# A change to a kernel

A Trainium2 kernel in raw Bass. Each change is traced through the code before it is run; then its result is given, and at the end why.

## The inputs

From the reference program:

~~~python
kernel_name = 'mk_adaln_d1_jaxref_r8_dee7d3'
~~~

The reference program's inputs, by name, type and shape:

~~~text
L0_attn_hidden_states: float32 [16, 256, 256]
L0_attn_wq_a: float32 [192, 256]
L0_attn_q_norm_w: float32 [192]
L0_attn_wq_b: float32 [3072, 192]
L0_attn_wkv_a: float32 [128, 256]
L0_attn_kv_norm_w: float32 [64]
L0_attn_wkv_b: float32 [4096, 64]
L0_attn_wo: float32 [256, 2048]
L0_ffn_router_weight: float32 [256]
L0_ffn_router_bias: float32 [1]
L0_ffn_w1: float32 [256, 1024]
L0_ffn_b1: float32 [1024]
L0_ffn_w2: float32 [1024, 256]
L0_ffn_b2: float32 [256]
L0_c: float32 [16, 256]
L0_wmod: float32 [256, 1536]
~~~

## The kernel

This version passes the check below. Parts that the changes do not touch are left out, as marked.

~~~python
from contextlib import ExitStack
import numpy as np
import concourse.bass as bass
from concourse import mybir
F32 = mybir.dt.float32
F32R = mybir.dt.float32r
ACT = mybir.ActivationFunctionType
ALU = mybir.AluOpType
P = 128
B, S, D = 16, 256, 256
NH, QL, KL, DR, DN, DV = 16, 192, 64, 64, 128, 128
DFF = 1024
NT = S // P
KD = D // P
NP = NH // 2
NG = NP // 4
# ... lines 17 to 19 left out
NF = DFF // P
# ... lines 21 to 28 left out
def adaln_layer(nc, x, q_norm_w, router_w, router_b, w1, b1, w2, b2, wmod, c_cols, wa_cols, wqn_rows, wqp_cols, wkv_rows,
                wo_cols, kw_both, ident_in, mask_in, rope_rows, rope_tokens, out):
    mod_rows = nc.dram_tensor("mod_rows", (B, 4 * D), F32, kind="Internal").ap()
    with ExitStack() as ctx:
# ... lines 33 to 36 left out
        banks = ctx.enter_context(nc.psum_tensor("bank", [P, 8, 512], F32))
        bank = [banks[:, i, :] for i in range(8)]
        x_sb = sb("x_sb", [P, B * NT * D])
        ident = sb("ident", [P, P])
# ... lines 41 to 56 left out
        act_hi = sb("act_hi", [P, NF * S], F32R, t_ctx)
        act_lo = sb("act_lo", [P, NF * S], F32R, t_ctx)
# ... lines 59 to 62 left out
        act_full = sb("act_full", [P, NF * S])
# ... lines 64 to 82 left out
        mod_g = sb("mod_g", [P, 2, D])
        h2 = sb("h2", [P, 2, NT * D])
        h2_n = sb("h2_n", [P, NT * D])
# ... lines 86 to 155 left out
        f_sum = sb("f_sum", [P, NT * D])
        f_mix = sb("f_mix", [P, NT * D])
        f_gate = sb("f_gate", [P, NT * D])
        f_out = sb("f_out", [P, 2, NT * D])
        f_wg = sb("f_wg", [P, NT * D])
        f_bw = sb("f_bw", [P, NT * D])
        f_rest = sb("f_rest", [P, NT * D])
# ... lines 163 to 212 left out
        a_qgen = sem("a_qgen")
        a_rot = sem("a_rot")
        a_latq = sem("a_latq")
# ... lines 216 to 231 left out
        ld_ffn = [sem("ld_w1"), sem("ld_w2")]
        ld_ffn_small = sem("ld_ffn_small")
        ld_modh = [sem("ld_modh_even"), sem("ld_modh_odd")]
        ld_modg = [sem("ld_modg_even"), sem("ld_modg_odd")]
# ... lines 236 to 242 left out
        f_h2 = sem("f_h2")
        f_rout = sem("f_rout")
        f_tanh = sem("f_tanh")
        f_summed = sem("f_summed")
        f_ht = sem("f_ht")
# ... lines 248 to 250 left out
        f_act = sem("f_act")
        f_lo = sem("f_lo")
        f_down = sem("f_down")
        f_mixed = sem("f_mixed")
        f_half = sem("f_half")
        f_own = sem("f_own")
        f_weight = sem("f_weight")
        f_bias = sem("f_bias")
        f_scaled_last = sem("f_scaled_last")
        f_gated = sem("f_gated")
        f_done = sem("f_done")
        stored = [sem("stored_even"), sem("stored_odd")]
# ... lines 263 to 279 left out
        def last_batches(b, n):
            return isinstance(b, int) and b + n >= B
        block = ctx.enter_context(nc.Block())
        @block.sync
        def _(sp):
# ... lines 285 to 292 left out
            sp.dma_start(ident[:, :], ident_in).then_inc(ld_ident, 16)
# ... lines 294 to 318 left out
            def load_g(b, slot):
                sp.dma_start(mod_g[:, slot, :], mod_rows[bass.ds(b, 1), 3 * D:4 * D].broadcast_to([P, D])).then_inc(ld_modg[slot], 16)
# ... lines 321 to 329 left out
            sp.dma_start(w1_nat.rearrange("p (k n) -> p k n", k=KD), w1.rearrange("(k p) n -> p k n", p=P)).then_inc(ld_ffn[0], 16)
            sp.dma_start(w2_nat.rearrange("p (k n) -> p k n", k=NF), w2.rearrange("(k p) n -> p k n", p=P)).then_inc(ld_ffn[1], 16)
            def next_h(b, slot):
                sp.wait_ge(f_h2, b + 1)
                load_h(b + 2, slot)
            def next_g(b, slot):
                sp.wait_ge(f_gated, b + 1)
                load_g(b + 2, slot)
            def store(b, slot):
                sp.wait_ge(f_done, b + 1)
# ... lines 340 to 352 left out
            for t in range(NT):
                sp.wait_ge(f_done, B + t)
# ... lines 355 to 358 left out
        def _(pe):
# ... lines 360 to 374 left out
            def turn_x(n):
# ... lines 376 to 380 left out
                for k in range(KD):
                    for t in range(NT):
                        last = nc.tensor.transpose(bank[0][:, k * S + t * P:k * S + t * P + P],
                                                   xhat[:, n % 2, t * D + k * P:t * D + k * P + P], ident[:, :])
                last.then_inc(p_ht, 1)
            def project_x(n, t):
# ... lines 387 to 391 left out
                for k in range(KD):
                    c0 = k * S + t * P
                    last = mm(bank[2 + 2 * (n % 2) + t][:, 0:WA], h_t[:, n % 2, c0:c0 + P], wa_t[:, k * WA:k * WA + WA],
                              start=(k == 0), stop=(k == KD - 1))
                last.then_inc(p_proj, 1)
            def turn_q(n):
# ... lines 398 to 403 left out
                for t in range(NT):
                    nc.tensor.transpose(to[:, t * P:t * P + P], qn[:, n % 2, t * P:t * P + P], ident[:, :])
                nc.tensor.transpose(to[:, S:S + P], qn[:, n % 2, S:NT * QL], ident[:, :]).then_inc(p_tq, 1)
            def turn_k(n):
# ... lines 408 to 410 left out
                for t in range(NT):
                    last = nc.tensor.transpose(bank[6][:, t * P:t * P + P], keys[:, n % 2, t, :], ident[:, :])
# ... lines 413 to 444 left out
            def modulation(n):
# ... lines 446 to 450 left out
                for k in range(KD):
                    last = mm(bank[7][0:B, :], silu_t[:, k * B:k * B + B], wmod_late[:, k, n * 512:n * 512 + 512],
                              start=(k == 0), stop=(k == KD - 1))
                last.then_inc(s_mod, 1)
            def queries(b, p):
                if p == 0:
                    pe.wait_ge(q_hi_done, 2 * (b + 1))
                if later(b, 1) or p >= 1:
                    pe.wait_ge(a_latq, NP * b + p)
                else:
                    pe.wait_ge(p_hsb, B)
                w = [slice(p * 256 + tile * P, p * 256 + tile * P + P) for tile in range(2)]
# ... lines 463 to 472 left out
                last.then_inc(a_qgen, 1)
            def scores(b, p, first=False):
# ... lines 475 to 478 left out
                for j in range(2):
                    if not first:
# ... lines 481 to 486 left out
            def turn_probs(b, p):
                u = NP * b + p
                pe.wait_ge(a_norm, u + 1)
                for j in range(2):
                    if later(b, 1) or p >= 1:
                        pe.wait_ge(a_pt[j], u)
                    for n in range(3):
                        last = nc.tensor.transpose(bank[3 + j][:, n * P:n * P + P], probs[:, p % 2, j, n * P:n * P + P], ident[:, :])
                    last.then_inc(a_ptr, 1)
            def weigh(b, g):
                n2 = NG * b + g
# ... lines 498 to 511 left out
            def project(b, g, half, pairs):
                n2 = NG * b + g
                pe.wait_ge(a_olo, 2 * n2 + half + 1)
                if g == 0 and half == 0:
                    if later(b, 1):
                        pe.wait_ge(a_gated, b)
                    else:
                        pe.wait_ge(p_kq, B)
                for i in pairs:
                    w = slice((4 * g + 2 * half + i) * D, (4 * g + 2 * half + i) * D + D)
                    for t in range(NT):
                        last = three(bank[7][:, t * D:t * D + D], (o_hi[:, i * S + t * P:i * S + t * P + P], o_lo[:, i * S + t * P:i * S + t * P + P]),
                                     (wout_hi[:, w], wout_lo[:, w]), g == 0 and half == 0 and i == 0 and t == 0,
                                     g == NG - 1 and half == 1 and i == 1, skip_group_check=True)
                if 1 in pairs:
                    last.then_inc(a_out, 1)
            def before(b, p, lag):
# ... lines 529 to 534 stand in the diff
                    if first and p == 0:
                        turn_q(B - 1)
                        turn_k(B - 1)
                    if not first or p >= 2:
                        turn_probs(*before(b, p, 2))
                    if p + 2 < NP:
                        queries(b, p + 2)
                    elif not last:
# ... lines 543 to 548 stand in the diff
                        project(*group(b, p, 7), 1, (0,))
                    if p % 4 == 0 and not first:
                        project(*group(b, p, 8), 1, (1,))
            def turn_h(b, slot):
# ... lines 553 to 559 stand in the diff
                for j in range(2):
                    f = 2 * g + j
                    for k in range(KD):
                        w = slice(k * DFF + f * P, k * DFF + f * P + P)
                        last = three(bank[g][:, j * S:j * S + S], (w1_hi[:, w], w1_lo[:, w]),
                                     (h2_hi[:, k * S:k * S + S], h2_lo[:, k * S:k * S + S]), k == 0, k == KD - 1)
# ... lines 566 to 591 left out
                    turn_k(b - 1)
            turn_q(B - 2)
            turn_k(B - 2)
            attention(0, first=True)
# ... lines 596 to 604 stand in the diff
            weigh(B - 1, NG - 1)
            up_first(2)
            project(B - 1, NG - 1, 0, (0, 1))
            up_first(3)
            project(B - 1, NG - 1, 1, (0, 1))
            leave(pe, "tensor")
            def down(b, slot, first=False):
                if not first:
                    pe.wait_ge(f_summed, b)
                for g in range(NF // 2):
                    if first:
                        pe.wait_ge(f_w, NF // 2 + g + 1)
                    pe.wait_ge(f_lo, (NF // 2) * b + g + 1)
                    for f in (2 * g, 2 * g + 1):
                        for t in range(NT):
                            a = slice(f * S + t * P, f * S + t * P + P)
                            done = three(bank[4 + t][:, 0:D], (act_hi[:, a], act_lo[:, a]),
                                         (w2_hi[:, f * D:f * D + D], w2_lo[:, f * D:f * D + D]), f == 0, f == NF - 1)
                    if g == 1:
                        turn_h(b + 1, 1 - slot)
                done.then_inc(f_down, 1)
            def up(b):
                pe.wait_ge(f_hsplit, b + 1)
                for g in range(NF // 2):
                    pe.wait_ge(f_act, (b - 1) * (NF // 2) + g + 1)
                    up_part(b, g)
            def down_last():
                b = B - 1
                pe.wait_ge(f_summed, b)
# ... lines 634 to 640 stand in the diff
                    done.then_inc(f_half, 1)
            down(0, 0, first=True)
            with pe.Fori(0, (B - 2) // 2) as i:
                for slot in range(2):
# ... lines 645 to 649 left out
        def _(dve):
# ... lines 651 to 666 left out
            v.tensor_tensor(silu_t[:, :], c_t[:, :], sig_t[:, :], ALU.mult).then_inc(silu_done, 1)
            def statistics(i, part=0, parts=1):
# ... lines 669 to 671 left out
                for n in range(n0 + part * size, n0 + part * size + size):
                    last = v.bn_stats(bn_raw[:, n, :], x_sb[:, n * D:n * D + D])
# ... lines 674 to 676 left out
            def moments(i):
                c = slice(*GROUPS[i])
                even, odd = bn_raw[:, c, 0:3], bn_raw[:, c, 3:6]
                v.tensor_tensor(tok_mean[:, c], even[:, :, 1], odd[:, :, 1], ALU.add)
                v.tensor_tensor(tok_gap[:, c], even[:, :, 1], odd[:, :, 1], ALU.subtract)
                link(v.tensor_tensor(tok_m2[:, c], even[:, :, 2], odd[:, :, 2], ALU.add))
                link(v.scalar_tensor_tensor(out=tok_gap2[:, c], in0=tok_gap[:, c], scalar=0.25, in1=tok_gap[:, c],
                                            op0=ALU.mult, op1=ALU.mult))
                link(v.scalar_tensor_tensor(out=tok_shift[:, c], in0=tok_m2[:, c], scalar=1.0 / D, in1=tok_gap2[:, c],
                                            op0=ALU.mult, op1=ALU.add))
                v.tensor_scalar_add(tok_var[:, c], tok_shift[:, c], LN_EPS).then_inc(var_done, 1)
            def shift(i):
                c = slice(*GROUPS[i])
                dve.wait_ge(rstd_done, i + 1)
                link(v.scalar_tensor_tensor(out=tok_shift[:, c], in0=tok_mean[:, c], scalar=-0.5, in1=tok_rstd[:, c],
                                            op0=ALU.mult, op1=ALU.mult))
            def normed(n):
                if n >= 2:
                    dve.wait_ge(p_ht, n - 1)
                for t in range(NT):
                    g = n * NT + t
                    last = v.tensor_scalar(xhat[:, n % 2, t * D:t * D + D], x_sb[:, g * D:g * D + D],
                                           tok_rstd[:, g:g + 1], tok_shift[:, g:g + 1], ALU.mult, ALU.add)
                last.then_inc(p_xhat, 1)
            def rows(n):
# ... lines 702 to 710 left out
                for c0, n0, n1 in ((0, 0, P), (S, P, QL)):
                    v.tensor_tensor(qn[:, s, c0:c0 + NT * (n1 - n0)].rearrange("p (t c) -> p t c", t=NT), src[:, :, n0:n1],
                                    r[:, :, 0:1].broadcast_to([P, NT, n1 - n0]), ALU.mult)
                v.tensor_tensor(keys[:, s, :, 0:KL], src[:, :, QL:QL + KL], r[:, :, 1:2].broadcast_to([P, NT, KL]), ALU.mult)
                v.tensor_tensor(kr_cos[:, s, :, :], src[:, :, r0:r2], rope_tok[:, :, 0:DR], ALU.mult)
                v.tensor_tensor(kr_sin[:, s, :, 0:DR // 2], src[:, :, r1:r2], rope_tok[:, :, DR:DR + DR // 2], ALU.mult)
                v.tensor_tensor(kr_sin[:, s, :, DR // 2:DR], src[:, :, r0:r1], rope_tok[:, :, DR + DR // 2:2 * DR],
                                ALU.mult).then_inc(p_rows, 1)
# ... lines 719 to 723 left out
            def absorb(b):
                kind, m = fold(b)
                src = bank[7]
                if kind == 0:
                    dve.wait_ge(s_wq_hi, m + 1)
                    v.scalar_tensor_tensor(out=lat_part(wq_lo0[:, :], m), in0=src[:, 0:S].rearrange("p (n c) -> p n c", n=2), scalar=qw[:, 0:1],
                                           in1=lat_part(wq_hi0[:, :].bitcast(F32), m), op0=ALU.mult, op1=ALU.subtract)
                    v.scalar_tensor_tensor(out=lat_part(wq_hl1[KW1:P, :], m), in0=src[0:KW1, S:2 * S].rearrange("p (n c) -> p n c", n=2),
                                           scalar=qw[0:KW1, 1:2], in1=lat_part(wq_hl1[0:KW1, :].bitcast(F32), m),
                                           op0=ALU.mult, op1=ALU.subtract).then_inc(s_wq_lo, 1)
                if kind == 1:
                    dve.wait_ge(s_wout_hi, m + 1)
                    w = slice(2 * m * D, 2 * m * D + 2 * D)
                    v.scalar_tensor_tensor(out=wout_lo[:, w], in0=src[:, :], scalar=kw_col[:, 0:1], in1=wout_hi[:, w].bitcast(F32),
                                           op0=ALU.mult, op1=ALU.subtract).then_inc(s_wout_free, 1)
            def pe_low(i):
# ... lines 740 to 743 left out
                v.scalar_tensor_tensor(out=pe_part(lo, g), in0=nat[:, g * NP // 2:(g + 1) * NP // 2, :], scalar=w,
                                       in1=pe_part(hi.bitcast(F32), g), op0=ALU.mult, op1=ALU.subtract).then_inc(pe_lo_done, 1)
# ... lines 746 to 748 left out
            def split_q(b, part):
                dve.wait_ge(q_hi_done, 2 * b + part + 1)
                if part == 0:
                    last = v.tensor_tensor(q_lo0[:, :], qn_t0[:, bass.ds(b * S, S)], q_hi0[:, :].bitcast(F32), ALU.subtract)
                else:
                    for t in range(NT):
                        row, col = slice(t * KW1, t * KW1 + KW1), slice(t * P, t * P + P)
                        last = v.tensor_tensor(q_lo1[0:KW1, col], qn_t1[row, bass.ds(b * P, P)], q_hi1[row, col].bitcast(F32), ALU.subtract)
                last.then_inc(q_split, 1)
            def masked(b, p):
                u = NP * b + p
                if not isinstance(b, int) or u >= 2:
                    dve.wait_ge(a_exp, 2 * (u - 1))
                for j in range(2):
# ... lines 763 to 765 left out
                    v.tensor_tensor_reduce(out=o[:, 0:P], in0=s[:, 0:P], in1=mask_pad[:, P:2 * P], scale=-SCALE, scalar=3.0e38,
                                           op0=ALU.add, op1=ALU.min, accum_out=m[:, 2 * j:2 * j + 1])
                    v.tensor_tensor_reduce(out=o[:, P:SCORE], in0=s[:, P:SCORE], in1=mask_pad[:, :], scale=-SCALE, scalar=3.0e38,
                                           op0=ALU.add, op1=ALU.min, accum_out=m[:, 2 * j + 1:2 * j + 2]).then_inc(a_masked, 1)
            def rotate(b, p):
                u = NP * b + p
                dve.wait_ge(a_qgen, u + 1)
                if not isinstance(b, int) or u >= 2:
                    dve.wait_ge(a_query, u - 1)
                src = bank[0][:, S:2 * S]
                v.tensor_tensor(pe_cos[:, p % 2, :], src, rope[:, 0:S], ALU.mult)
                v.stream_shuffle(pe_rot[:, p % 2, :], src, SWAP16).then_inc(a_rot, 1)
            def keep_pt(b, p):
                u = NP * b + p
                dve.wait_ge(a_ptr, 2 * u + 1)
                if not isinstance(b, int) or u >= 4:
                    dve.wait_ge(a_pv, NG * b + p // 4)
                v.tensor_copy(pt[:, p % 4, 0, :], bank[3][:, 0:SCORE]).then_inc(a_pt[0], 1)
            def invert(b, p):
                u = NP * b + p
                dve.wait_ge(a_exp, 2 * (u + 1))
                if not isinstance(b, int) or u >= 2:
                    dve.wait_ge(a_norm, u - 1)
                v.reciprocal(row_inv[:, p % 2, :], row_sum[:, p % 2, :]).then_inc(a_inv, 1)
            def split_o(b, g, half):
                dve.wait_ge(a_ohi, 2 * (NG * b + g) + half + 1)
                v.tensor_tensor(o_lo[:, :], bank[5 + half][:, :], o_hi[:, :].bitcast(F32), ALU.subtract).then_inc(a_olo, 1)
            def gate(b, t):
                if t == 0:
                    dve.wait_ge(a_out, 2 * NG * (b + 1))
                    dve.wait_ge(gate_loaded, 16 * (b + 1))
                    dve.wait_ge(gated_free, b + 1)
                last = v.tensor_tensor(gated[:, t * D:t * D + D], bank[7][:, t * D:t * D + D], gate_a[:, :], ALU.mult)
                if t == NT - 1:
                    last.then_inc(a_gated, 1)
            def before(b, p, lag):
                return (b, p - lag) if p >= lag else (b - 1, p - lag + NP)
            def group(b, p, lag):
# ... lines 804 to 817 stand in the diff
                    if p + 2 < NP:
                        rotate(b, p + 2)
                    elif not last:
                        rotate(b + 1, p + 2 - NP)
                    if last and p == 0:
                        variance(0)
                    if last and p == 2:
# ... lines 825 to 834 stand in the diff
                        split_q(b + 1, 0)
                        split_q(b + 1, 1)
            def chain(b, n, ins):
                ins.then_inc(vec_step, 1)
                dve.wait_ge(vec_step, 2 * b + base + n)
            def variance(b):
                if isinstance(b, int) and b == B - 1:
                    dve.wait_ge(gated_free, B + 1)
                for t in range(NT):
                    last = v.bn_stats(f_bn[:, t, :], x_sb[:, bass.ds((b * NT + t) * D, D)])
# ... lines 845 to 850 left out
            def normed2(b, first=False):
                dve.wait_ge(f_rstd_done, b + 1)
                v.scalar_tensor_tensor(out=f_shift[:, :], in0=f_stat[:, :, 0], scalar=-1.0, in1=f_rstd[:, :],
                                       op0=ALU.mult, op1=ALU.mult).then_inc(f_shifted, 1)
                if not first:
                    dve.wait_ge(f_scaled, b)
                dve.wait_ge(f_shifted, b + 1)
                for t in range(NT):
                    last = v.tensor_scalar(h2_n[:, t * D:t * D + D], x_sb[:, bass.ds((b * NT + t) * D, D)],
                                           f_rstd[:, t:t + 1], f_shift[:, t:t + 1], ALU.mult, ALU.add)
                last.then_inc(f_xhat, 1)
            def low_w(n):
                dve.wait_ge(f_hi_w, n + 1)
                g = n % (NF // 2)
                if n < NF // 2:
                    v.tensor_tensor(w1_part(w1_lo[:, :], g), w1_part(w1_nat, g), w1_part(w1_hi[:, :].bitcast(F32), g),
                                    ALU.subtract).then_inc(f_w, 1)
                else:
                    v.tensor_tensor(w2_part(w2_lo[:, :], g), w2_part(w2_nat, g), w2_part(w2_hi[:, :].bitcast(F32), g),
                                    ALU.subtract).then_inc(f_w, 1)
# ... lines 871 to 876 stand in the diff
                v.tensor_tensor(act_lo[:, a], act_full[:, a], act_hi[:, a].bitcast(F32), ALU.subtract).then_inc(f_lo, 1)
            statistics(0)
            shift(0)
            normed(0)
# ... lines 881 to 921 left out
                rows(b)
            keep_k(B - 2)
            base = step[0]
            attention(0, first=True)
# ... lines 926 to 937 stand in the diff
                split_o(B - 1, NG - 1, half)
            leave(dve, "vector")
            def score(b, slot):
                dve.wait_ge(f_h2, b + 1)
                if not isinstance(b, int) or b >= 2:
                    dve.wait_ge(f_tanh, b - 1)
                carry_wait()
                for t in range(NT):
                    last = v.tensor_tensor_reduce(out=rout_junk[:, t, :], in0=h2[:, slot, t * D:t * D + D], in1=rw_row[:, :],
                                                  scale=1.0, scalar=0.0, op0=ALU.mult, op1=ALU.add,
                                                  accum_out=rout[:, slot, t:t + 1])
                last.then_inc(f_rout, 1)
            def mix(b, slot):
                dve.wait_ge(f_down, b + 1)
                if not isinstance(b, int) or b >= 1:
                    dve.wait_ge(f_gated, b)
                for t in range(NT):
                    v.tensor_tensor(f_sum[:, t * D:t * D + D], bank[4 + t][:, 0:D], b2_row[:, :], ALU.add)
                dve.wait_ge(f_tanh, b + 1)
                last = v.tensor_scalar(rout_w[:, slot, :], rout_t[:, slot, :], 1.0, 0.5, ALU.add, ALU.mult)
                last.then_inc(f_summed, 1)
                dve.wait_ge(f_summed, b + 1)
                for t in range(NT):
                    last = v.scalar_tensor_tensor(out=f_mix[:, t * D:t * D + D], in0=f_sum[:, t * D:t * D + D],
                                                  scalar=rout_w[:, slot, t:t + 1], in1=h2[:, slot, t * D:t * D + D],
                                                  op0=ALU.mult, op1=ALU.add)
                last.then_inc(f_mixed, 1)
            def finish_last():
                dve.wait_ge(f_tanh, B)
                v.tensor_scalar(rout_w[:, 1, :], rout_t[:, 1, :], 1.0, 0.5, ALU.add, ALU.mult).then_inc(f_summed, 1)
                dve.wait_ge(f_summed, B)
                dve.wait_ge(ld_modg[1], 16 * (B // 2))
                for t in range(NT):
                    last = v.tensor_scalar(f_wg[:, t * D:t * D + D], mod_g[:, 1, :], rout_w[:, 1, t:t + 1], None, ALU.mult)
                last.then_inc(f_weight, 1)
                dve.wait_ge(f_weight, 1)
                wide = b2_row[:, :].rearrange("p (a d) -> p a d", a=1).broadcast_to([P, NT, D])
# ... lines 975 to 982 stand in the diff
                    col = slice(t * D, t * D + D)
                    dve.wait_ge(f_half, t + 1)
                    v.tensor_tensor(f_mix[:, col], bank[4 + t][:, 0:D], f_wg[:, col], ALU.mult).then_inc(f_scaled_last, 1)
                    dve.wait_ge(f_scaled_last, t + 1)
                    v.tensor_tensor(f_out[:, 1, col], f_mix[:, col], f_rest[:, col], ALU.add).then_inc(f_done, 1)
            def products(b):
                split_act(b, 0)
                if not last_batches(b, 2):
# ... lines 991 to 997 stand in the diff
                    normed2(b + 2)
# ... lines 999 to 1004 stand in the diff
            products(0)
            for t in range(NT):
                gate(B - 1, t)
            enter(dve, "vector", 1)
            dve.wait_ge(ld_ffn_small, 16 * 4)
# ... lines 1010 to 1016 stand in the diff
                feed(2 * i + 1, 1)
            feed(B - 4, 0)
            feed(B - 3, 1)
# ... lines 1020 to 1023 left out
        def _(act):
# ... lines 1025 to 1027 left out
            act.dma_start(x_sb[:, n0 * D:n1 * D].rearrange("p (n d) -> p n d", d=D),
# ... lines 1029 to 1037 left out
            def modulated(n):
# ... lines 1039 to 1043 left out
                for k in range(KD):
# ... lines 1045 to 1081 left out
            def round_q(b, part):
                src = bass.ds(b * S, S)
                if isinstance(b, int) and b == 0:
                    act.wait_ge(p_kq, 1)
                if part == 0:
                    if not isinstance(b, int) or b >= 1:
                        act.wait_ge(a_qgen, NP * b)
# ... lines 1089 to 1094 left out
            def swap_key(b, half):
                if half == 0 and (not isinstance(b, int) or b >= 2):
                    act.wait_ge(a_score, 2 * NP * (b - 1))
                if isinstance(b, int) and b == 0:
                    act.wait_ge(p_kk, 1)
                own, other = slice(half * 64, half * 64 + 64), slice(64 - half * 64, P - half * 64)
                a(key_sw[own, bass.ds((b % 2) * S, S)], key_t[other, bass.ds(b * S, S)], ACT.Copy).then_inc(k_swapped, 1)
            def latent_rows(b, p):
                u = NP * b + p
                act.wait_ge(a_rot, u + 1)
                if not isinstance(b, int) or u >= 2:
# ... lines 1106 to 1108 left out
                a(query[64:128, p % 2, S:2 * S], src[64:128, 0:S], ACT.Copy).then_inc(a_latq, 1)
            def exps(b, p, j):
                u = NP * b + p
                if j == 0 and (not isinstance(b, int) or u >= 2):
# ... lines 1113 to 1115 left out
                for t, c in enumerate((slice(0, P), slice(P, SCORE))):
# ... lines 1117 to 1120 left out
            def keep_pt(b, p):
                u = NP * b + p
                act.wait_ge(a_ptr, 2 * u + 2)
                if not isinstance(b, int) or u >= 4:
                    act.wait_ge(a_pv, NG * b + p // 4)
                a(pt[:, p % 4, 1, :], bank[4][:, 0:SCORE], ACT.Copy).then_inc(a_pt[1], 1)
            def keep_latent(b):
                if not isinstance(b, int) or b >= 1:
                    act.wait_ge(a_pv, NG * b)
# ... lines 1130 to 1133 left out
            def round_o(b, g, half):
                n2 = NG * b + g
                act.wait_ge(a_pv, n2 + 1)
                if not isinstance(b, int) or n2 >= 1 or half:
                    act.wait_ge(a_out, 2 * n2 + half)
                a(o_hi[:, :], bank[5 + half][:, :], ACT.Copy).then_inc(a_ohi, 1)
            def before(b, p, lag):
                return (b, p - lag) if p >= lag else (b - 1, p - lag + NP)
            def group(b, p, lag):
                return (b, (p - lag) // 4) if p >= lag else (b - 1, (p - lag + NP) // 4)
            def attention(b, first=False, last=False):
                for p in range(NP):
                    if p + 1 < NP:
# ... lines 1147 to 1156 stand in the diff
                        keep_q(B - 1)
                    exps(b, p, 0)
                    if p in (0, 4) and not last:
                        swap_key(b + 1, p // 4)
                    if p == 5 and not last:
# ... lines 1162 to 1172 stand in the diff
                    act.wait_ge(f_up, (NF // 2) * b)
                a(h2_hi[:, :], bank[0 if first else 6][:, :], ACT.Copy).then_inc(f_hhi, 1)
            def high_w(n):
                g = n % (NF // 2)
                if n < NF // 2:
                    a(w1_part(w1_hi[:, :], g), w1_part(w1_nat, g), ACT.Copy).then_inc(f_hi_w, 1)
                else:
                    a(w2_part(w2_hi[:, :], g), w2_part(w2_nat, g), ACT.Copy).then_inc(f_hi_w, 1)
# ... lines 1181 to 1200 left out
                    swap_key(0, b - 7)
            keep_q(B - 2)
            keep_latent(0)
            attention(0, first=True)
# ... lines 1205 to 1212 stand in the diff
                high_w(4 + n)
            round_o(B - 1, NG - 1, 0)
            a(warm[:, :], half_neg[:, 0:1], ACT.Gelu_apprx_tanh)
            round_o(B - 1, NG - 1, 1)
            leave(act, "scalar")
            def gelus(b, first=False):
                if first:
                    act.wait_ge(f_w, NF // 2)
                else:
                    act.wait_ge(f_down, b)
                for g in range(NF // 2):
# ... lines 1224 to 1229 stand in the diff
            def router(b, slot):
                act.wait_ge(f_rout, b + 1)
                if not isinstance(b, int) or b >= 2:
                    act.wait_ge(f_mixed, b - 1)
                a(rout_t[:, slot, :], rout[:, slot, :], ACT.Tanh, bias=rb_col[:, 1:2], scale=0.5).then_inc(f_tanh, 1)
            gelus(0, True)
# ... lines 1236 to 1243 stand in the diff
                    router(2 * i + 2 + slot, slot)
            gelus(B - 1)
        @block.gpsimd
        def _(pool):
# ... lines 1248 to 1256 left out
            def token_rstd(i):
                c = slice(*GROUPS[i])
                pool.wait_ge(var_done, i + 1)
                g.tensor_tensor(tok_rstd[:, c], tok_var[:, c], half_neg[:, c], ALU.pow).then_inc(rstd_done, 1)
            def scale_kv(n):
# ... lines 1262 to 1265 left out
                g.tensor_tensor(part, part, kw_row[:, :].rearrange("p (a c) -> p a c", a=1).broadcast_to([P, 4, KL]),
                                ALU.mult).then_inc(kv_scaled, 1)
            def rms(n):
                s = n % 2
                pool.wait_ge(p_sq, 2 * n + 2)
                link(g.tensor_tensor(rms_var[:, s, :], sumsq[:, s, :], rms_eps[:, :], ALU.add))
# ... lines 1272 to 1274 left out
            def finish_keys(n):
# ... lines 1276 to 1278 left out
                for t in range(NT):
# ... lines 1280 to 1282 left out
                    last = g.tensor_tensor(dst, runs(kr_cos[:, s, t, :]), runs(kr_sin[:, s, t, :]), ALU.add)
                last.then_inc(p_norm, 1)
            def limited_gates(part):
# ... lines 1286 to 1295 left out
                if part == 2:
                    link(g.tensor_tensor(up, up, side, ALU.mult))
                if part == 3:
                    link(g.tensor_scalar(side, raw[:, 0::3, :], 0.0, None, ALU.is_lt))
                if part == 4:
                    link(g.tensor_tensor(down, down, side, ALU.mult))
                if part == 5:
                    link(g.tensor_tensor(lim[:, 0::3, :], up, down, ALU.add))
                if part == 6:
                    g.tensor_scalar(lim[:, 1, :], raw[:, 2, :], 1.0, None, ALU.add)
                    g.tensor_copy(lim[:, 2, :], raw[:, 1, :]).then_inc(mod_out_done, 1)
            base_u = B + 1 + 7
            def finish_rope(b, p):
                u = NP * b + p
                pool.wait_ge(a_rot, u + 1)
                g.tensor_tensor(pe_rot[:, p % 2, :], pe_rot[:, p % 2, :], rope[:, S:2 * S], ALU.mult).then_inc(pool_step, 1)
                done = 2 * u + base_u - (1 if isinstance(b, int) and u == 0 else 0)
                pool.wait_ge(pool_step, done + 1)
                pool.wait_ge(a_latq, u + 1)
                g.tensor_tensor(query[0:64, p % 2, S:2 * S], pe_rot[0:64, p % 2, :], pe_cos[0:64, p % 2, :], ALU.add).then_inc(pool_step, 1)
                pool.wait_ge(pool_step, done + 2)
                g.tensor_tensor(query[64:128, p % 2, 0:S], pe_rot[64:128, p % 2, :], pe_cos[64:128, p % 2, :], ALU.add).then_inc(a_query, 1)
                pool.wait_ge(a_query, u + 1)
            def normalise(b, p):
# ... lines 1320 to 1322 left out
                for t, (c0, n) in enumerate(((0, P), (P, S))):
                    part = probs[:, p % 2, :, c0:c0 + n]
                    last = g.tensor_tensor(part, part, inv[:, :, t:t + 1].broadcast_to([P, 2, n]), ALU.mult)
                last.then_inc(a_norm, 1)
            def rstd(b):
                pool.wait_ge(f_var_done, b + 1)
                g.tensor_tensor(f_rstd[:, :], f_var[:, :], half_neg[:, 0:NT], ALU.pow).then_inc(f_rstd_done, 1)
            def scale_rows(b, slot, nth):
                pool.wait_ge(ld_modh[slot], 16 * nth)
                pool.wait_ge(f_xhat, b + 1)
                for t in range(NT):
                    last = g.tensor_tensor(h2_m[:, t * D:t * D + D], h2_n[:, t * D:t * D + D], mod_h[:, slot, 0:D], ALU.mult)
                last.then_inc(f_scaled, 1)
            def shift_rows(b, slot):
                pool.wait_ge(f_scaled, b + 1)
                if not isinstance(b, int) or b >= 2:
                    pool.wait_ge(f_mixed, b - 1)
                for t in range(NT):
                    last = g.tensor_tensor(h2[:, slot, t * D:t * D + D], h2_m[:, t * D:t * D + D], mod_h[:, slot, D:2 * D], ALU.add)
                last.then_inc(f_h2, 1)
                pool.wait_ge(f_h2, b + 1)
            def add_out(b):
                pool.wait_ge(a_gated, b + 1)
                rows = x_sb[:, bass.ds(b * NT * D, NT * D)]
                g.tensor_tensor(rows, rows, gated[:, :], ALU.add).then_inc(gated_free, 1)
                pool.wait_ge(gated_free, b + 2)
            def attention(b, first=False, last=False):
                for p in range(NP):
                    if p + 1 < NP:
                        finish_rope(b, p + 1)
                    elif not last:
# ... lines 1354 to 1360 stand in the diff
                    if last and p == 2:
# ... lines 1362 to 1369 stand in the diff
            rms(0)
            for b in range(B):
                if b == B - 2:
                    pool.wait_ge(ld_rope, 32)
# ... lines 1374 to 1385 left out
                if b in (4, 5, 6, 8, 9, 10, 11):
                    limited_gates((4, 5, 6, 8, 9, 10, 11).index(b))
            attention(0, first=True)
            with pool.Fori(1, B - 1) as b:
# ... lines 1390 to 1395 stand in the diff
                pool.wait_ge(ld_modg[slot], 16 * (before + 1))
                if not isinstance(before, int) or before:
                    pool.wait_ge(stored[slot], 16 * before)
                for t in range(NT):
                    last = g.tensor_tensor(f_gate[:, t * D:t * D + D], f_mix[:, t * D:t * D + D], mod_g[:, slot, :], ALU.mult)
                last.then_inc(f_gated, 1)
                pool.wait_ge(f_gated, b + 1)
                g.tensor_tensor(f_out[:, slot, :], f_gate[:, :], x_sb[:, bass.ds(b * NT * D, NT * D)], ALU.add).then_inc(f_done, 1)
                pool.wait_ge(f_done, b + 1)
            def ahead(b, slot, nth):
                rstd(b)
                scale_rows(b, slot, nth)
            def two_steps(i):
# ... lines 1409 to 1413 left out
                if not isinstance(i, int) or i < B // 2 - 2:
# ... lines 1415 to 1417 left out
            ahead(2, 0, 2)
            add_out(B - 1)
            enter(pool, "gpsimd", 1)
            two_steps(0)
# ... lines 1422 to 1436 stand in the diff
    rows = [DN + half * 32 + g * 16 + j for half, g in RUNS for j in range(16)]
    heads = wq_b.reshape(NH, DN + DR, QL)
    return {"c_cols": c.reshape(B, KD, P).transpose(2, 1, 0).reshape(P, KD * B),
            "wa_cols": np.concatenate([wq_a, wkv_a]).reshape(WA, KD, P).transpose(2, 1, 0).reshape(P, KD * WA),
# ... lines 1441 to 1445 left out
def shape_constants():
# ... lines 1447 to 1455 left out
    return {"ident": np.eye(P, dtype=f), "mask": masks, "rope_rows": rows.astype(f), "rope_tokens": tokens.astype(f)}
def kernel(**inputs):
# ... lines 1458 to 1462 left out
    given["L0_ffn_b1"] = given["L0_ffn_b1"].reshape(NF, P).T
# ... lines 1464 to 1472 left out
~~~

## The check

Each version is built for the chip and then run in the instruction-level simulator with its race detector on. The run must end, and the outputs must be finite and agree with the reference within bounds. A version can fail by a data race, a semaphore race, a deadlock, NaN or inf, wrong values, a read of memory that it has not written, or a refusal by the build. The simulator fills memory that was never written with NaN and refuses most reads of bytes that still belong to an earlier tile.

## Change 1, to the kernel above

~~~diff
--- before.py
+++ after.py
@@ -529,6 +529,14 @@
                 return (b, p - lag) if p >= lag else (b - 1, p - lag + NP)
             def group(b, p, lag):
                 return (b, (p - lag) // 4) if p >= lag else (b - 1, (p - lag + NP) // 4)
+            def turn_first():
+                pe.wait_ge(f_h2, 1)
+                pe.wait_ge(a_latq, NP * B)
+                for k in range(KD):
+                    for t in range(NT):
+                        last = nc.tensor.transpose(bank[0][:, k * S + t * P:k * S + t * P + P],
+                                                   h2[:, 0, t * D + k * P:t * D + k * P + P], ident[:, :])
+                last.then_inc(f_ht, 1)
             def attention(b, first=False, last=False):
                 for p in range(NP):
                     scores(b, p, first and p == 0)
@@ -543,6 +551,8 @@
                         queries(b + 1, p + 2 - NP)
                     if p % 4 == 1 and (not first or p >= 5):
                         weigh(*group(b, p, 5))
+                    if last and p == 6:
+                        turn_first()
                     if p % 4 == 2 and (not first or p >= 6):
                         project(*group(b, p, 6), 0, (0, 1))
                     if p % 4 == 3 and (not first or p >= 7):
@@ -553,7 +563,7 @@
                 pe.wait_ge(f_h2, b + 1)
                 for k in range(KD):
                     for t in range(NT):
-                        last = nc.tensor.transpose(bank[0 if isinstance(b, int) and b == 0 else 6][:, k * S + t * P:k * S + t * P + P],
+                        last = nc.tensor.transpose(bank[6][:, k * S + t * P:k * S + t * P + P],
                                                    h2[:, slot, t * D + k * P:t * D + k * P + P], ident[:, :])
                 last.then_inc(f_ht, 1)
             def up_part(b, g):
@@ -596,9 +606,8 @@
             with pe.Fori(1, B - 1) as b:
                 attention(b)
             attention(B - 1, last=True)
-            turn_h(0, 0)
+            project(B - 1, NG - 2, 1, (1,))
             turn_probs(B - 1, NP - 2)
-            project(B - 1, NG - 2, 1, (1,))
             up_first(0)
             turn_probs(B - 1, NP - 1)
             up_first(1)
@@ -634,7 +643,7 @@
                 for t in range(NT):
                     for f in range(NF):
                         if t == 0:
-                            pe.wait_ge(f_lo, (NF // 2) * b + f // 2 + 1)
+                            pe.wait_ge(f_lo, (NF // 2) * b + f // 2 + 1 + (1 if f == NF - 1 else 0))
                         a = slice(f * S + t * P, f * S + t * P + P)
                         done = three(bank[4 + t][:, 0:D], (act_hi[:, a], act_lo[:, a]),
                                      (w2_hi[:, f * D:f * D + D], w2_lo[:, f * D:f * D + D]), f == 0, f == NF - 1)
@@ -804,14 +813,18 @@
                 return (b, (p - lag) // 4) if p >= lag else (b - 1, (p - lag + NP) // 4)
             def attention(b, first=False, last=False):
                 for p in range(NP):
+                    if last and p >= NP - 2:
+                        invert(b, p - 1)
+                        split_o(b, 0, p - NP + 2)
                     masked(b, p)
                     if first and p == 0:
                         keep_k(B - 1)
                     if not first or p >= 1:
-                        invert(*before(b, p, 1))
+                        if not last or p < NP - 2:
+                            invert(*before(b, p, 1))
                     if p == 5 and not first:
                         gate(b - 1, 1)
-                    if p % 4 in (2, 3) and (not first or p >= 6):
+                    if p % 4 in (2, 3) and (not first or p >= 6) and (not last or p < NP - 2):
                         split_o(*group(b, p, 4 + p % 4), p % 4 - 2)
                     if not first or p >= 2:
                         keep_pt(*before(b, p, 2))
@@ -825,10 +838,10 @@
                         normed2(0, True)
                     if last and p == 5:
                         variance(1)
+                    if last and p == NP - 2:
+                        low_w(0)
                     if last and p == NP - 1:
-                        normed2(1)
-                        low_w(0)
-                        low_w(1)
+                        split_h(0)
                     if p == 4 and not first:
                         gate(b - 1, 0)
                     if p == 5 and not last:
@@ -871,6 +884,10 @@
             def split_h(b):
                 dve.wait_ge(f_hhi, b + 1)
                 v.tensor_tensor(h2_lo[:, :], bank[0 if isinstance(b, int) and b == 0 else 6][:, :], h2_hi[:, :].bitcast(F32), ALU.subtract).then_inc(f_hsplit, 1)
+            def split_last(f):
+                dve.wait_ge(f_act, (NF // 2) * B + f - NF + 2)
+                a = slice(f * S, f * S + S)
+                v.tensor_tensor(act_lo[:, a], act_full[:, a], act_hi[:, a].bitcast(F32), ALU.subtract).then_inc(f_lo, 1)
             def split_act(b, g):
                 dve.wait_ge(f_act, (NF // 2) * b + g + 1)
                 a = slice(g * 512, g * 512 + 512)
@@ -926,12 +943,13 @@
             with dve.Fori(1, B - 1) as b:
                 attention(b)
             attention(B - 1, last=True)
+            keep_pt(B - 1, NP - 2)
             invert(B - 1, NP - 1)
-            split_h(0)
+            low_w(1)
             low_w(2)
+            keep_pt(B - 1, NP - 1)
             low_w(3)
-            keep_pt(B - 1, NP - 2)
-            keep_pt(B - 1, NP - 1)
+            normed2(1)
             for n in range(4):
                 low_w(4 + n)
             for half in range(2):
@@ -975,8 +993,8 @@
                 v.tensor_tensor(f_bw[:, :].rearrange("p (t d) -> p t d", t=NT), f_wg[:, :].rearrange("p (t d) -> p t d", t=NT), wide,
                                 ALU.mult).then_inc(f_bias, 1)
                 dve.wait_ge(f_bias, 1)
-                dve.wait_ge(f_own, 1)
-                v.tensor_tensor(f_rest[:, :], f_bw[:, :], f_sum[:, :], ALU.add).then_inc(f_bias, 1)
+                dve.wait_ge(f_own, 2)
+                v.tensor_tensor(f_rest[:, :], f_bw[:, :], h2_n[:, :], ALU.add).then_inc(f_bias, 1)
                 dve.wait_ge(f_bias, 2)
                 dve.wait_ge(stored[1], 16 * (B // 2 - 1))
                 for t in range(NT):
@@ -991,7 +1009,11 @@
                     variance(b + 2)
                 split_act(b, 1)
                 split_act(b, 2)
-                split_act(b, 3)
+                if last_batches(b, 1):
+                    split_last(NF - 2)
+                    split_last(NF - 1)
+                else:
+                    split_act(b, 3)
                 if not last_batches(b, 1):
                     split_h(b + 1)
                 if not last_batches(b, 2):
@@ -999,6 +1021,9 @@
             def feed(b, slot, last=False):
                 mix(b - 1, 1 - slot)
                 products(b)
+                if isinstance(b, int) and b == 1:
+                    score(1, 1)
+                    dve.wait_ge(f_rout, 2)
                 if not last:
                     score(b + 1, 1 - slot)
             dve.wait_ge(f_w, NF)
@@ -1010,7 +1035,6 @@
             v.tensor_scalar(rb_col[:, 1:2], rb_col[:, 0:1], 0.5, None, ALU.mult)
             score(0, 0)
             dve.wait_ge(f_rout, 1)
-            score(1, 1)
             feed(1, 1)
             with dve.Fori(1, B // 2 - 2) as i:
                 feed(2 * i, 0)
@@ -1147,10 +1171,18 @@
                         latent_rows(b, p + 1)
                     elif not last:
                         latent_rows(b + 1, 0)
+                    if last and p == NP - 2:
+                        act.wait_ge(a_qgen, NP * B)
+                        act.wait_ge(ld_ffn[0], 16)
+                        high_w(0)
                     if p % 4 in (2, 3) and (not first or p >= 6):
                         round_o(*group(b, p, 4 + p % 4), p % 4 - 2)
                     if p == 2 and not first:
                         keep_latent(b)
+                    if last and p == NP - 2:
+                        high_w(1)
+                    if last and p == NP - 1:
+                        round_h(0, True)
                     if not first or p >= 2:
                         keep_pt(*before(b, p, 2))
                     if first and p == 0:
@@ -1162,11 +1194,6 @@
                         round_q(b + 1, 0)
                         round_q(b + 1, 1)
                     exps(b, p, 1)
-                    if last and p >= NP - 2:
-                        act.wait_ge(a_qgen, NP * B)
-                        act.wait_ge(ld_ffn[0], 16)
-                        for n in range(2):
-                            high_w(2 * (p - NP + 2) + n)
             def round_h(b, first=False):
                 act.wait_ge(f_ht, b + 1)
                 if not first:
@@ -1205,8 +1232,9 @@
             with act.Fori(1, B - 1) as b:
                 attention(b)
             attention(B - 1, last=True)
-            round_h(0, True)
             keep_pt(B - 1, NP - 2)
+            high_w(2)
+            high_w(3)
             keep_pt(B - 1, NP - 1)
             act.wait_ge(ld_ffn[1], 16)
             for n in range(4):
@@ -1224,6 +1252,8 @@
                     act.wait_ge(f_up, (NF // 2) * b + g + 1)
                     for j in range(2):
                         f = 2 * g + j
+                        if f == NF - 1 and isinstance(b, int) and b == B - 1:
+                            last.then_inc(f_act, 1)
                         for dst in (act_hi, act_full):
                             last = a(dst[:, f * S:f * S + S], bank[g][:, j * S:j * S + S], ACT.Gelu_apprx_tanh, bias=b1_col[:, f:f + 1])
                     last.then_inc(f_act, 1)
@@ -1236,8 +1266,14 @@
             round_h(1)
             enter(act, "scalar", 1)
             router(0, 0)
+            gelus(1)
+            round_h(2)
             router(1, 1)
-            with act.Fori(0, (B - 2) // 2) as i:
+            router(2, 0)
+            gelus(2)
+            round_h(3)
+            router(3, 1)
+            with act.Fori(1, (B - 2) // 2) as i:
                 for slot in range(2):
                     gelus(2 * i + 1 + slot)
                     round_h(2 * i + 2 + slot)
@@ -1354,7 +1390,7 @@
                         finish_rope(b + 1, 0)
                     if not first or p >= 1:
                         normalise(b, p - 1) if p else normalise(b - 1, NP - 1)
-                    if p == 6 and not first:
+                    if p == (7 if last else 6) and not first:
                         add_out(b - 1)
                     if last and p == 1:
                         rstd(0)
@@ -1362,8 +1398,6 @@
                         scale_rows(0, 0, 1)
                     if last and p == 4:
                         shift_rows(0, 0)
-                    if last and p == 6:
-                        rstd(1)
             pool.sem_inc(gated_free, 1)
             for i in range(3):
                 token_rstd(i)
@@ -1390,6 +1424,7 @@
                 attention(b)
             attention(B - 1, last=True)
             normalise(B - 1, NP - 1)
+            rstd(1)
             leave(pool, "gpsimd")
             def finish(b, slot, before):
                 pool.wait_ge(f_mixed, b + 1)
@@ -1422,15 +1457,13 @@
             with pool.Fori(1, B // 2 - 2) as i:
                 two_steps(i)
             two_steps(B // 2 - 2)
+            pool.wait_ge(ld_modg[1], 16 * (B // 2))
+            for t in range(NT):
+                last = g.tensor_tensor(h2_n[:, t * D:t * D + D], h2[:, 1, t * D:t * D + D], mod_g[:, 1, :], ALU.mult)
+            last.then_inc(f_own, 1)
+            pool.wait_ge(f_own, 1)
+            g.tensor_tensor(h2_n[:, :], h2_n[:, :], x_sb[:, (B - 1) * NT * D:B * NT * D], ALU.add).then_inc(f_own, 1)
             finish(B - 2, 0, B // 2 - 1)
-            pool.wait_ge(ld_modg[1], 16 * (B // 2))
-            pool.wait_ge(f_summed, B - 1)
-            for t in range(NT):
-                last = g.tensor_tensor(f_gate[:, t * D:t * D + D], h2[:, 1, t * D:t * D + D], mod_g[:, 1, :], ALU.mult)
-            last.then_inc(f_gated, 1)
-            pool.wait_ge(f_gated, B)
-            pool.wait_ge(f_mixed, B - 1)
-            g.tensor_tensor(f_sum[:, :], f_gate[:, :], x_sb[:, (B - 1) * NT * D:B * NT * D], ALU.add).then_inc(f_own, 1)
 INS = ['L0_attn_hidden_states', 'L0_attn_q_norm_w', 'L0_ffn_router_weight', 'L0_ffn_router_bias', 'L0_ffn_w1', 'L0_ffn_b1', 'L0_ffn_w2',
        'L0_ffn_b2', 'L0_wmod']
 def laid_out(c, wq_a, wkv_a, wq_b, wkv_b, wo, kv_norm):
~~~

### Trace

1. The diff in order.
- PE: `turn_first` transposes h2 slot 0 into bank 0 (waits `f_h2`, `a_latq`; increments `f_ht`), placed at last p == 6. `turn_h` always uses bank 6. `turn_h(0, 0)` goes, and `project(B - 1, NG - 2, 1, (1,))` moves before `turn_probs(B - 1, NP - 2)`. `down_last` waits one more `f_lo` for f == 7.
- DVE: in the last attention, `invert` and `split_o` move ahead of `masked` at p = 6, 7. `low_w(0)` goes to p = 6, `split_h(0)` to p = 7, and `normed2(1)` and the `keep_pt` pair are re-placed. `split_last` is new. `finish_last` waits `f_own` 2 and reads h2_n in place of f_sum. `score(1, 1)` moves into `feed(1, 1)`.
- ACT: `high_w(0..3)` and `round_h(0, True)` move, `gelus(B-1)` gets an extra `f_act`, and the first loop trip is peeled with `router(1, 1)` later.
- Pool: `add_out(b - 1)` moves to p = 7 in the last attention and `rstd(1)` after it. The final own-row work (h2_n, `f_own` twice) moves ahead of `finish(B - 2, ...)`.

2. `turn_first`. Can bank 0 still be in use? `rotate(b, p)` reads `bank[0][:, S:2 * S]` and increments `a_rot`; `latent_rows` waits `a_rot` u + 1 and increments `a_latq`. `a_latq` 128 therefore covers all query readers, and PE issues no `queries` after p = 5 of the last batch. `f_h2` 1 comes from `shift_rows(0, 0)` at pool p = 4. `f_ht` is still incremented once for batch 0. This closes.

3. Last attention, p = 6, as a possible cycle. DVE waits `invert(15, 5)`, which needs `exps(15, 5, 1)`, already fed by `masked(15, 5)`. Then `split_o(15, 0, 0)` needs `a_ohi` 61, from `round_o` in ACT p = 6. ACT before it does `latent_rows(15, 7)` (rotate 7 ran at DVE p = 5), waits `a_qgen` 128 (queries 7 ran at PE p = 5) and runs `high_w(0)`. `round_o` needs `weigh(15, 0)`, PE p = 5, whose probs come from pairs 0 to 3, kept by both engines by p = 5. No edge returns to DVE p = 6. At p = 7, `round_o(15, 0, 1)` needs `a_out` 61, from `project(15, 0, 0)` at PE p = 6. That needs the `a_olo` given at DVE p = 6, and `turn_first`, already satisfied. No cycle shows.

4. Weight order. High order is 0, 1 at p = 6, then 2, 3; low order is 0, 1, 2, 3, so `f_hi_w` n + 1 and `f_w` keep their meaning. `round_h(0, True)` at ACT p = 7 needs `f_ht` 1 from PE p = 6; `split_h(0)` needs `f_hhi` 1. The allocation lines for h2_hi and h2_lo are left out, so their overlap with attention buffers is not decided here.

5. `normed2(1)` needs `f_rstd_done` 2, from pool `rstd(1)` after `normalise(15, 7)`, which needs `invert(B - 1, NP - 1)`. That stands ahead of it on DVE, so no deadlock. `add_out(14)` at p = 7 is before `gate(B - 1, 0)`, which waits `gated_free` 16: one initial increment plus fifteen adds. Closed.

6. Scores and routers. DVE runs `mix(0)` with `f_tanh` 1 from `router(0, 0)`, then `products(1)`, `score(1, 1)`, `f_rout` 2 and `score(2, 0)`. ACT runs `gelus(1)`, `round_h(2)`, then `router(1, 1)`. `round_h(2)` needs h2 of batch 2, released by `f_mixed` 1 of `mix(0)`. `mix(1)` needs `f_tanh` 2, whose router needs only `f_rout` 2. h2 slot 1 is overwritten by `shift_rows(3, 1)` only after `f_mixed` 2, later on DVE than the score. Closed.

7. The `f_lo` and `f_act` counts at b = 15. `split_last(6)` waits 4·16 + 6 − 8 + 2 = 64, `split_last(7)` waits 65. `gelus(15)` gives 61, 62, 63, then 64 after f = 6 and 65 after f = 7. In `down_last`, f = 6 waits 64 and f = 7 waits 65. They match.

8. New h2_n use at the end. Pool multiplies h2 slot 1 by mod_g slot 1 into h2_n. The last reader of h2_n, `scale_rows(15, ...)`, is closed by pool's own wait `f_scaled` b + 1 in `shift_rows`, and h2 by its `f_h2` wait. mod_g slot 1 reaches 128 after `next_g(13)`, which needs `f_gated` 14, from `finish(13)`, earlier on pool. The second op waits `f_own` 1. DVE reads h2_n after `f_own` 2. The data are right.

9. What did the old position order? Formerly `finish(B - 2, ...)` ran first, then `f_own`; the DVE wait on `f_own` therefore came after pool's f_mix read and its `f_done` 15. Now `f_own` 2 is given before `finish(14)` starts. `finish(14)` waits `f_mixed` 15, then executes `g.tensor_tensor(f_gate..., f_mix..., mod_g..., ALU.mult).then_inc(f_gated, 1)`.

Question: does something else hold back DVE's `v.tensor_tensor(f_mix[:, col], bank[4 + t][:, 0:D], f_wg[:, col], ...)` in `finish_last`? Its waits are `f_tanh` 16, `f_summed` 16, `ld_modg[1]` 128, `f_weight` 1, `f_bias` 1, `f_own` 2, `f_bias` 2, `stored[1]` 112 and `f_half` t + 1.
- `ld_modg[1]` 128 follows `f_gated` 14, batch 13.
- `stored[1]` 112 is seven odd stores, batches 1 to 13.
- `f_half` comes from PE, which waits `f_summed` 15 and `f_lo`; these lead to DVE and ACT `gelus(15)` (on `f_down` and `f_up`).
- `mix(14)` waits only `f_gated` 14.

None reaches `f_gated` 15. The left-out lines 1020 to 1023 have room only for the last feeds, the `finish_last` call and the next decorator.

10. So pool's read of f_mix for batch 14 and DVE's write of f_mix for batch 15 have no edge between them. The Trainium skill describes engines as independent processors joined only through semaphores, and calls unsynced access to the same memory a hazard. That the matmuls usually give pool time does not order it.

11. A second consequence: `f_done` gets increments from pool (`finish(14)`, count 15) and from DVE (counts 16, 17) without order. SP's `store(14)` wait for 15 could be met by DVE's. This DVE increment comes after the f_mix write and f_scaled_last, so the f_mix conflict is met first.

12. Weighing: counts, wait cycles and operands otherwise hold; aliasing of early h2_hi writes stays undecided. The forecast is a data race on f_mix between pool `finish(14)` and DVE `finish_last`, with the `f_done` semaphore race behind it.

Verdict before the run: it fails with a data race (chance of passing: 7 in 100).

### Result

The version failed with a data race.

~~~text
RaceCondition: Single-core race (core 0)
WRITE(f_mix) without proper synchronization with prior op READ(f_mix) which is Pool instruction #889, but this WRITE is only synchronized with Pool instructions through #888.
Prior Instruction I-5577 :  PL TensorTensor wait:S[stored_even]>=112 out=[dt.float32@f_gate_set:[[512, 128], [1, 256]]] in=[dt.float32@f_mix_set:[[512, 128], [1, 256]], dt.float32@mod_g_set:[[512, 128], [1, 256]]] op=AluOpType.mult 
Current Instruction I-3707 : DVE TensorTensor wait:S[f_half]>=1 out=[dt.float32@f_mix_set:[[512, 128], [1, 256]]] in=[dt.float32@bank_set+2048:[[4096, 128], [1, 256]], dt.float32@f_wg_set:[[512, 128], [1, 256]]] op=AluOpType.mult  update:S[f_scaled_last]++1
~~~

## Trying a fix

Step 9 found it: Pool #889 is the `f_mix` read in `finish(B - 2, ...)`, #888 the add giving `f_own` 2; DVE I-3707 is the unheld write. A DVE wait for `f_done` 15 orders both this and step 11's counts, which another scratch buffer would not.

~~~diff
--- before.py
+++ after.py
@@ -997,4 +997,5 @@
                 v.tensor_tensor(f_rest[:, :], f_bw[:, :], h2_n[:, :], ALU.add).then_inc(f_bias, 1)
                 dve.wait_ge(f_bias, 2)
+                dve.wait_ge(f_done, B - 1)
                 dve.wait_ge(stored[1], 16 * (B // 2 - 1))
                 for t in range(NT):
~~~

Pool gives `f_done` 15 only after waiting for `f_gated` 15, which its `f_mix` read increments, so the DVE write follows that read. DVE's increments 16 and 17 then follow the fifteen that `store` counts. No cycle shows: `finish(14)` needs `f_mixed` 15, given earlier on DVE, and older loads and stores. The early own-row work stays. What remains is a fault in the last few instructions or in values not yet compared. Chance of passing: 90 in 100.

The patched version passed the check.

The pass confirms that the added wait removes the reported race; the patched version was not run on a chip. No run showed the `f_done` race that step 11 predicted, so that half of the cure rests on the code. The patch cures the fault and keeps the own-row work early. It gives up overlapping DVE's first f_mix product with Pool's last f_out add: `f_gated` 15 there, with `f_done` 15 before DVE's f_out add, would be the tighter placement; that was not run.

## Why change 1 failed

The deciding rule is the Trainium skill's overview: engines are joined only by semaphores, and unsynced access to one memory is a real hazard. Before the change, `finish` preceded the one increment of `f_own` on Pool's queue, so `dve.wait_ge(f_own, 1)` covered the read as well. On a chip batch 14 could thus take batch 15's values; the delay from the matmuls is no order (not run).

The trace in hindsight. Steps 9 and 10 decided it: they listed DVE's waits and found none that reaches `f_gated` 15.

Step 9 has one false phrase, "`mix(14)` waits only `f_gated` 14": `mix` also waits for `f_down` 15, `f_tanh` 15 and its own `f_summed` 15. None of these comes from Pool's `finish(14)`, so the finding stands.

Step 9 guessed at the left-out lines 1020 to 1023. Step 4 left the aliasing of h2_hi and h2_lo open; the patched version's pass settles that for the simulator only.

To carry over. When a signalling operation is moved earlier on its engine's queue, list the instructions it used to follow and check whether the waiter relied on that signal for them as well, such as a buffer's last read.
